# A change to a kernel

A Trainium2 kernel in raw Bass. Each change is traced through the code before it is run; then its result is given, and at the end why.

## The kernel

This version passes the check below. Parts that the changes do not touch are left out, as marked.

~~~python
import concourse.bass as bass
from concourse import mybir
from contextlib import ExitStack
fp32 = mybir.dt.float32
fp32r = mybir.dt.float32r
bf16 = mybir.dt.bfloat16
u32 = mybir.dt.uint32
ALU = mybir.AluOpType
ACT = mybir.ActivationFunctionType
AX = mybir.AxisListType
def flamingo(nc, a, out, scratch):
    P = 128
    B, S, D = a["x"].shape
    T = B * S
    NC = D // P
    HALF = T // 2
# ... lines 17 to 26 left out
    QB = a["L1_xattn_w_kc_q"].shape[2]
    QH = QB // 2
# ... lines 29 to 35 left out
    G2 = a["L1_ffn_Wk"].shape[1] // P
    HG = NH2 // G2
    E1 = a["L1_ffn_Wg"].shape[0]
    U0 = B * NC
# ... lines 40 to 42 left out
    with ctx:
        def sb(name, shape, dt=fp32, stack=ctx):
            return stack.enter_context(nc.sbuf_tensor(name, shape, dt))
        def sem(name):
            return ctx.enter_context(nc.semaphore(name))
# ... lines 48 to 66 left out
        PS = ctx.enter_context(nc.psum_tensor("PS", [P, 8, 512], fp32))
# ... lines 68 to 84 left out
        att0 = dict(D=sb("d0", [S, 3, HPC, S], stack=st), P=sb("p0", [S, 2, HPC, S], stack=st),
                    T=sb("pt0", [S, 2, HPC, S], stack=st), mx=sb("mx0", [S, 2, HPC], stack=st),
# ... lines 87 to 102 left out
                m["hs"] = sb(f"{tag}_hs", [P, NC, T], stack=stack)
# ... lines 104 to 119 left out
        HI = 4
# ... lines 121 to 124 left out
        kcq = sb("kcq", [P, HI, QB], stack=st2)
        wqr = sb("wqr", [QH, HI, 2, DC], stack=st2)
        wkr = sb("wkr", [DC, HI, DC], stack=st2)
        woh = sb("woh", [P, HI, NC, P], stack=st2)
# ... lines 129 to 137 left out
        rp = sb("rp", [QH, 2, 4, HALF], stack=st2)
        rr = sb("rr", [QH, 2, 2, HALF], stack=st2)
# ... lines 140 to 145 left out
        qb = sb("qb", [P, H1, S], fp32r, stack=st3)
# ... lines 147 to 163 left out
        R = sb("R", [P, NC, T], stack=st)
# ... lines 165 to 170 left out
        wq2 = sb("wq2", [P, NC, HG * P], stack=st2)
        wo2 = sb("wo2", [P, HG, D], stack=st2)
# ... lines 173 to 182 left out
        vg = sb("vg", [S, B, P], stack=st3)
        o2 = sb("o2", [P, HG, B, S], stack=st3)
        att2 = dict(D=sb("d2", [S, 3, HG, S], stack=st3), P=sb("p2", [S, 2, HG, S], stack=st3),
                    T=sb("pt2", [S, 2, HG, S], stack=st3), mx=sb("mx2", [S, 2, HG], stack=st3),
# ... lines 187 to 203 left out
        stage = sem("stage")
        ld_x, ld_in, ld_small = sem("ld_x"), sem("ld_in"), sem("ld_small")
        made = sem("made")
        gate_s = sem("gate_s")
        tr_pe, tr_act, tr_dve = sem("tr_pe"), sem("tr_act"), sem("tr_dve")
        NORMS = ("n0", "n1", "n2", "n3", "r0", "r1")
        ns = {k: sem(f"norm_{k}") for k in ("mean", "xc", "sq", "var", "sd", "rs")}
        p0 = {k: sem(f"l0_{k}") for k in ("q", "qe", "k", "v", "kx", "o", "vz")}
        ATT = ("s", "mx", "sub", "exp", "sum", "rec", "norm", "t", "pte", "pv", "pve")
        at = {k: sem(f"att_{k}") for k in ATT}
        RTR = ("lg", "lge", "top", "sig", "wt", "t", "te", "st", "x")
        ro0 = {k: sem(f"ro0_{k}") for k in RTR}
        ro2 = {k: sem(f"ro2_{k}") for k in RTR}
        def moe_sems(tag):
            s = {k: sem(f"{tag}_{k}") for k in ("gu", "sg", "act", "ah", "al", "d", "whi", "wlo", "hm", "hh", "hl")}
            s["ld"] = [sem(f"{tag}_ld{i}") for i in range(4)]
            s["sc"] = [sem(f"{tag}_sc{i}") for i in range(2)]
            return s
# ... lines 222 to 233 stand in the diff
        def end_stage(eng, turn):
            eng.drain().then_inc(stage, 1)
# ... lines 236 to 247 stand in the diff
        GH = H1 // 4
        LK, L0, L1_ = H1 - 3, H1 - 2, H1 - 1
        def latent_batches(eng, turn):
            turn(0, True, False)
            with eng.Fori(1, B - 1) as it:
                turn(it, False, False)
            turn(B - 1, False, True)
        def half(h):
            return slice(h * HALF, (h + 1) * HALF)
        def toks(b):
            return slice(b * S, (b + 1) * S)
        def tr_groups():
            for c in range(NC):
                for h in range(2):
                    yield ([(xtok[:, h * HB + j, c * P:(c + 1) * P], j * S, S) for j in range(HB)], P,
                           xT[:, c, half(h)], HALF)
            for h in range(2):
                yield ([(ctok[:, h * HB + j, :], j * S, S) for j in range(HB)], DC, c0T[:, half(h)], HALF)
# ... lines 266 to 273 left out
        def _(sp):
# ... lines 275 to 289 left out
            def route_store(ro, rT, dst, E):
                sp.wait_ge(ro["te"], 2)
# ... lines 292 to 295 left out
            def load_slice(m, ms, v, slot, first, gate, up, down, weights=None, halves=False):
# ... lines 297 to 301 left out
                ld = ms["ld"][slot]
                sp.dma_start(m["wf"][:, slot, 0:2, :], gate).then_inc(ld, 16)
                sp.dma_start(m["wf"][:, slot, 2:4, :], up).then_inc(ld, 16)
                if halves:
                    sp.dma_start(m["wf"][:, slot, 4, :], down[:, 0, :]).then_inc(ld, 16)
                    sp.dma_start(m["wf"][:, slot, 5, :], down[:, 1, :]).then_inc(ld, 16)
                else:
                    sp.dma_start(m["wf"][:, slot, 4:6, :], down).then_inc(ld, 16)
                if weights is not None:
                    sp.dma_start(m["wb"][:, slot, :], weights).then_inc(ld, 16)
            gu0 = a["L0_ffn_gate_up_proj"].rearrange("e (c p) n -> e p c n", p=P)
            dn0 = a["L0_ffn_down_proj"].rearrange("e (j p) (m n) -> e j p m n", p=P, n=P)
            def load0(it, first):
                for j in range(2 * SL0):
                    ex = it * 2 + j // SL0
                    k = j % SL0
                    if k == 0:
                        if not first:
                            sp.wait_ge(ms0["hm"], ex - 1)
                        sp.dma_start(m0["sc"][:, j // SL0, :],
                                     scratch[bass.ds(ex, 1), :].to_broadcast([P, T])).then_inc(ms0["sc"][j // SL0], 16)
# ... lines 323 to 327 left out
            with sp.Fori(1, E0 // 2) as it:
                load0(it, False)
            for k in range(SL0):
                load_slice(m0, ms0, E0 * SL0 + k, k, False,
# ... lines 332 to 339 stand in the diff
            wkr_d = a["L1_xattn_W_kr"].rearrange("h p r -> p h r")
            wo1 = a["L1_xattn_Wo"].rearrange("(o p) (h k) -> p h o k", p=P, k=P)
# ... lines 342 to 360 stand in the diff
                sp.dma_start(tab[0:KL, KT - 1, :], src[KP * (KT - 1):SK, :]).then_inc(xb["tab"], 16)
            def load_keys(b):
                cb = a["ctx_512"][bass.ds(b, 1), :, :]
                sp.dma_start(kin[:, 0:KT - 1, :],
                             cb[:, 0:KP * (KT - 1), :].rearrange("o (t p) d -> p (o t) d", p=KP)).then_inc(xb["ld"], 16)
                sp.dma_start(kin[0:KL, KT - 1, :],
                             cb[:, KP * (KT - 1):SK, :].rearrange("o p d -> p (o d)")).then_inc(xb["ld"], 16)
            load_keys(0)
            with sp.Fori(1, B) as it:
# ... lines 370 to 392 stand in the diff
            wg1 = a["L1_ffn_Wg"].rearrange("e (c p) n -> e p c n", p=P)
            wu1 = a["L1_ffn_Wu"].rearrange("e (c p) n -> e p c n", p=P)
            wd1 = a["L1_ffn_Wd"].rearrange("e p (m n) -> e p m n", n=P)
            def load1(it, first):
                for j in range(4):
                    v = it * 4 + j
                    load_slice(m1, ms1, v, j, first, wg1[v], wu1[v], wd1[v],
                               scratch[bass.ds(v + E0, 1), :].to_broadcast([P, T]))
            load1(0, True)
            with sp.Fori(1, E1 // 4) as it:
# ... lines 403 to 413 left out
        def _(pool):
# ... lines 415 to 435 left out
            def normalise(m, n0, u):
                pool.wait_ge(at["rec"], n0 + u + 1)
                if u >= 2:
                    pool.wait_ge(at["t"], n0 + u - 1)
                pool.tensor_tensor(m["P"][:, u % 2], m["D"][:, u % 3],
                                   m["sm"][:, u % 3, :, None].to_broadcast([S, HPC, S]), ALU.mult).then_inc(at["norm"], 1)
            def expand(u):
                b, c = u // NC, u % NC
                if u >= 4:
                    pool.wait_ge(at["pv"], u - 3)
# ... lines 446 to 465 left out
            def scaled_low(ex, slot, first):
# ... lines 467 to 469 left out
                pool.tensor_tensor(moe0["hl"][:, slot], moe0["hs"][:], moe0["hh"][:, slot].bitcast(fp32),
# ... lines 471 to 479 left out
            with pool.Fori(1, E0 // 2) as it:
# ... lines 481 to 483 left out
            for t in range(ST_MOE0, ST_XA):
                end_stage(pool, t)
            with pool.Fori(0, NA) as it:
                for u in range(2 * HI):
                    pool.wait_ge(xa["rp"], it * (8 * HI) + 4 * u + 4)
                    if u >= 2:
# ... lines 490 to 496 stand in the diff
                hs = slice(4 * q, 4 * q + 4)
                pool.tensor_copy(qb[:, hs, :], qs[:, bass.ds(b, 1), hs, :].rearrange("p o h s -> p (o h) s")).then_inc(xb["qb"], 1)
            def rotate_keys(b, n):
                def pairs(t):
# ... lines 501 to 504 left out
                if n == 0:
                    pool.wait_ge(xb["ld"], b * 32 + 32)
                    pool.wait_ge(xb["tab"], 64)
                    pool.tensor_tensor(pairs(kt2[:, :, 0:HH]), pairs(kin[:, :, HH:DC]), twice(ksin[:, :, 0:H2]), ALU.mult).then_inc(xb["k1"], 1)
                elif n == 1:
                    pool.tensor_tensor(pairs(kt2[:, :, HH:DC]), pairs(kin[:, :, 0:HH]), twice(ksin[:, :, H2:HH]), ALU.mult).then_inc(xb["k1"], 1)
                elif n == 2:
                    pool.wait_ge(xb["k1"], b * 3 + 2)
                    pool.tensor_tensor(pairs(kin), pairs(kin), twice(kcos), ALU.mult).then_inc(xb["k1"], 1)
                else:
                    pool.wait_ge(xb["k1"], b * 3 + 3)
                    pool.tensor_tensor(kr2[:], kin[:, :, None, :].to_broadcast([KP, KT, 2, DC]),
                                       kt2[:, :, None, :].to_broadcast([KP, KT, 2, DC]), ALU.add).then_inc(xb["kr"], 1)
# ... lines 518 to 542 left out
            latent_batches(pool, latent_pool)
            end_stage(pool, ST_XB)
            for t in range(ST_N3, ST_F):
                end_stage(pool, t)
            with pool.Fori(0, G2) as it:
# ... lines 548 to 554 stand in the diff
                for j in range(4):
                    low_weights(moe1, ms1, it * 4 + j, j, first)
            low1(0, True)
            with pool.Fori(1, E1 // 4) as it:
                low1(it, False)
# ... lines 560 to 563 left out
        def _(act):
# ... lines 565 to 571 left out
            def norm(t, src):
                s, n = ns, 2 * NORMS.index(t)
                for h in range(2):
# ... lines 575 to 579 left out
                    act.activation(sq[:, :, half(h)], inp[:, :, half(h)], ACT.Square).then_inc(s["sq"], 1)
                for h in range(2):
                    act.wait_ge(s["var"], n + h + 1)
                    act.activation(rstd[:, half(h)], PS[:, 2 + h, 0:HALF], ACT.Sqrt, bias=epsc[:, 0:1]).then_inc(s["sd"], 1)
            norm("n0", None)
            end_stage(act, ST_N0)
            for c in range(NC):
                for h in range(2):
                    act.wait_ge(p0["q"], c * 2 + h + 1)
                    act.activation(q0T[:, c, half(h)], PS[:, c * 2 + h, 0:HALF], ACT.Copy).then_inc(p0["qe"], 1)
# ... lines 590 to 594 left out
            def exps(m, n0, u, scale):
                act.wait_ge(at["sub"], n0 + u + 1)
                act.activation(m["D"][:, u % 3], m["D"][:, u % 3], ACT.Exp, scale=scale).then_inc(at["exp"], 1)
            def keep_transposed(m, n0, u):
                act.wait_ge(at["t"], n0 + u + 1)
                if u >= 2:
                    act.wait_ge(at["pv"], n0 + u - 1)
                act.activation(m["T"][:, u % 2].rearrange("p (k h) s -> p k (h s)", k=2), PS[0:S, 4:6, 0:4 * S],
                               ACT.Copy).then_inc(at["pte"], 1)
            def keep0(u):
                act.wait_ge(at["pv"], u + 1)
                act.activation(o0T[:, u % NC, toks(u // NC)], PS[:, 6 + u % 2, 0:S], ACT.Copy).then_inc(at["pve"], 1)
# ... lines 607 to 619 left out
            for h in range(2):
                act.wait_ge(ro0["t"], h + 1)
                act.activation(rT0[:, half(h)], PS[0:E0, 2 + h, 0:HALF], ACT.Copy).then_inc(ro0["te"], 1)
            end_stage(act, ST_RT0)
            def high_weights(m, ms, v, slot, turn, first, each):
                act.wait_ge(ms["ld"][slot], turn * each)
# ... lines 626 to 649 left out
            def scaled_high(ex, slot, first):
# ... lines 651 to 653 left out
                act.activation(moe0["hh"][:, slot], moe0["hs"][:], ACT.Copy).then_inc(ms0["hh"], 1)
# ... lines 655 to 663 left out
            with act.Fori(1, E0 // 2) as it:
# ... lines 665 to 667 left out
            end_stage(act, ST_MOE0)
            end_stage(act, ST_RES0)
            norm("n2", None)
            end_stage(act, ST_N2)
            with act.Fori(0, NA) as it:
                for h in range(HI):
                    bq = 2 * (h % 2)
                    act.wait_ge(xa["t"], it * HI + h + 1)
                    act.activation(wqhT[:, h].rearrange("p c k -> p (c k)"), PS[:, bq, 0:D], ACT.Copy).then_inc(xa["te"], 1)
                    act.activation(wohT[:, h], PS[:, bq, D:2 * D], ACT.Copy).then_inc(xa["te"], 1)
                    act.wait_ge(xa["f"], it * HI + h + 1)
                    act.activation(wp[:, h].rearrange("p c n -> p (c n)"), PS[0:QH, 4 + bq, 0:2 * P], ACT.Copy).then_inc(xa["fe"], 1)
                for s in range(2 * HI + 3):
                    if s < 2 * HI:
                        act.wait_ge(xa["qh"], it * (2 * HI) + s + 1)
                        if s >= 2:
                            act.wait_ge(xa["qb"], it * (2 * HI) + s - 1)
                        act.activation(qhk[:, s % 2], PS[:, s % 2, 0:HALF], ACT.Copy).then_inc(xa["qhe"], 1)
                    u = s - 3
                    if u >= 0:
                        act.wait_ge(xa["qp"], it * (2 * HI) + u + 1)
                        dst = qs[:, (u % 2) * HB:(u % 2) * HB + HB, bass.ds(it * HI + u // 2, 1), :]
                        act.activation(dst[0:DC].rearrange("p b o s -> p (b o) s"),
                                       PS[0:DC, 6 + u % 2, 0:HALF].rearrange("p (b s) -> p b s", s=S), ACT.Copy).then_inc(xa["qhi"], 1)
# ... lines 692 to 698 stand in the diff
                act.activation(kth[:, g * 4 * KP:g * 4 * KP + n], PS[:, KBANK[g], 0:n], ACT.Copy).then_inc(xb["kth"], 1)
            def exp_part(b, h, g):
                if g == 0:
                    act.wait_ge(xb["mx"], b * H1 + h + 1)
                n = KB if g < 2 else SK - 2 * KB
                act.activation(pr[h % 2][:, g * KB:g * KB + n], PS[0:S, (3 * h + g) % 4, 0:n], ACT.Exp, bias=nmx[:, h % 4:h % 4 + 1],
                               accum_out=sums[:, h % 4, g:g + 1]).then_inc(xb["ex"], 1)
            def high_group(b, h, g, first):
                act.wait_ge(xb["t"], b * NP + 3 * h + g + 1)
                if h % 4 == 0 and g == 0 and not (first and h < 8):
                    act.wait_ge(xb["pv"], b * (4 * GH) + h - 4)
                act.activation(pth[:, (h // 4) % 2, 4 * g:4 * g + 4, h % 4, :],
                               PS[0:KP, 5 + (3 * h + g) % 2, 0:4 * S].rearrange("p (t s) -> p t s", s=S), ACT.Copy).then_inc(xb["ph"], 1)
            def keep_context(b, q, turn, first):
                act.wait_ge(xb["pv"], b * (4 * GH) + 4 * q + 4)
# ... lines 714 to 717 left out
            def latent_act(b, first, last):
                for h in range(H1):
                    if h % 4 == 0:
                        if h >= 8:
                            keep_context(b, h // 4 - 2, b, first)
                        elif not first:
                            keep_context(b - 1, h // 4 + 2, b, first)
                    if 1 <= h <= 4:
                        if h == 1:
                            act.wait_ge(xb["kr"], b + 1)
                        if not first:
                            act.wait_ge(xb["pv"], b * (4 * GH) - 4 + h)
# ... lines 730 to 750 left out
            end_stage(act, ST_XB)
            norm("n3", None)
            end_stage(act, ST_N3)
            norm("r0", hT)
            end_stage(act, ST_R0)
            for n in range(2 * G2):
                act.wait_ge(fs["k"], n + 1)
                act.activation(k2[:, n // 2, half(n % 2)], PS[:, n, 0:HALF], ACT.Copy)
            end_stage(act, ST_KV)
            for n in range(2 * G2):
                act.wait_ge(fs["sw"], n + 1)
                act.activation(ksw[:, n // 2, half(n % 2)], PS[:, n, 0:HALF], ACT.Copy).then_inc(fs["swe"], 1)
            for b in range(B):
                act.wait_ge(fs["v"], b + 1)
                act.activation(v2[:, b, :], PS[0:S, b, :], ACT.Copy)
            end_stage(act, ST_KR)
            with act.Fori(0, G2) as it:
                for s in range(B + 3):
                    if s < B:
                        exps(att2, it * B + U0, s, SCALE1)
                    if 2 <= s < B + 2:
                        keep_transposed(att2, it * B + U0, s - 2)
                    if s >= 3:
                        u = s - 3
# ... lines 775 to 781 stand in the diff
            act.activation(sc2[:], PS[0:S, 0, 0:B * E1].rearrange("p (b e) -> p b e", e=E1), ACT.Sigmoid).then_inc(ro2["sig"], 1)
            act.activation(moe1["hh"][:, 0], h1[:], ACT.Copy).then_inc(ms1["hh"], 1)
            for h in range(2):
                act.wait_ge(ro2["t"], h + 1)
                act.activation(rT2[:, half(h)], PS[0:E1, 2 + h, 0:HALF], ACT.Copy).then_inc(ro2["te"], 1)
# ... lines 787 to 789 left out
            with act.Fori(1, E1 // 4) as it:
# ... lines 791 to 803 left out
        def _(dve):
# ... lines 805 to 809 left out
            def norm(t, src, dst, w=None):
# ... lines 811 to 817 left out
                for h in range(2):
                    dve.wait_ge(s["sd"], n + h + 1)
                    dve.reciprocal(sq[:, 0, half(h)], rstd[:, half(h)]).then_inc(s["rs"], 1)
# ... lines 821 to 835 left out
            def shift(m, n0, u):
                banks = PS[0:S, 2 * (u % 2):2 * (u % 2) + 2, 0:4 * S].rearrange("p k (h s) -> p k h s", h=4)
                dve.wait_ge(at["s"], n0 + u + 1)
                dve.tensor_reduce(m["mx"][:, u % 2].rearrange("p (k h) -> p k h", k=2), banks, AX.X, ALU.max).then_inc(at["mx"], 1)
                dve.wait_ge(at["mx"], n0 + u + 1)
                if u >= 3:
                    dve.wait_ge(at["norm"], n0 + u - 2)
                dve.tensor_tensor(m["D"][:, u % 3].rearrange("p (k h) s -> p k h s", k=2), banks,
                                  m["mx"][:, u % 2].rearrange("p (k h) -> p k h", k=2)[:, :, :, None].to_broadcast([S, 2, 4, S]),
                                  ALU.subtract).then_inc(at["sub"], 1)
            def inverse_sum(m, n0, u):
                dve.wait_ge(at["exp"], n0 + u + 1)
                dve.tensor_reduce(m["mx"][:, u % 2], m["D"][:, u % 3], AX.X, ALU.add).then_inc(at["sum"], 1)
                dve.wait_ge(at["sum"], n0 + u + 1)
                dve.reciprocal(m["sm"][:, u % 3], m["mx"][:, u % 2]).then_inc(at["rec"], 1)
# ... lines 851 to 888 left out
            def product(m, ms, n, k, first, slot=None, q=None):
# ... lines 890 to 894 left out
                else:
                    dve.tensor_tensor(m["aw"][:, k % 2], m["sg"][:, k % 2], PS[:, 2 * (k % 2) + 1, 0:HALF], ALU.mult).then_inc(ms["act"], 1)
                    dve.wait_ge(ms["act"], n + 1)
                    dve.tensor_tensor(m["act"][:, k % 4], m["aw"][:, k % 2], m["wb"][:, slot, half(q)], ALU.mult).then_inc(ms["aw"], 1)
# ... lines 899 to 914 left out
                dve.tensor_tensor(moe0["hs"][:], hT[:], moe0["sc"][:, slot:slot + 1, :].to_broadcast([P, NC, T]),
                                  ALU.mult).then_inc(ms0["hm"], 1)
            def moe0_turn(it, first, last=False):
                for e in range(2):
                    v = it * (2 * SL0) + e * SL0
                    slices(moe0, ms0, v, 1, first and e == 0, False)
                    if last and e == 1:
                        dve.wait_ge(ms0["hl"], E0)
                        dve.tensor_copy(moe0["hs"][:], hT[:]).then_inc(ms0["hm"], 1)
# ... lines 924 to 939 left out
            with dve.Fori(0, NA) as it:
                for h in range(HI):
                    bq = 2 * (h % 2)
                    dve.wait_ge(xa["t"], it * HI + h + 1)
                    dve.tensor_copy(wqrT[:, h].rearrange("p c k -> p (c k)"), PS[0:DC, bq + 1, 0:QB]).then_inc(xa["td"], 1)
                    dve.tensor_copy(wkrT[:, h], PS[0:DC, bq + 1, None, QB:QB + DC].to_broadcast([DC, 2, DC])).then_inc(xa["td"], 1)
                    dve.wait_ge(xa["f"], it * HI + h + 1)
                    dve.tensor_copy(w2x[:, bass.ds(it * HI + h, 1), :].rearrange("p o n -> p (o n)"),
                                    PS[:, 5 + bq, 0:D]).then_inc(xa["fd"], 1)
                dve.wait_ge(xa["rope"], 64)
                for u in range(2 * HI + 2):
                    if u < 2 * HI:
                        dve.wait_ge(xa["qb"], it * (2 * HI) + u + 1)
                        if u >= 2:
                            dve.wait_ge(xa["rr"], it * (4 * HI) + 2 * u - 2)
# ... lines 955 to 957 left out
                        o = [rp[:, u % 2, n].rearrange("p (b s) -> p b s", s=S) for n in range(4)]
                        dve.tensor_tensor(o[0], lo, cosl, ALU.mult).then_inc(xa["rp"], 1)
                        dve.tensor_tensor(o[1], hi, sinl, ALU.mult).then_inc(xa["rp"], 1)
                        dve.tensor_tensor(o[2], hi, cosh, ALU.mult).then_inc(xa["rp"], 1)
                        dve.tensor_tensor(o[3], lo, sinh, ALU.mult).then_inc(xa["rp"], 1)
                    w = u - 2
                    if w >= 0:
                        dve.wait_ge(xa["qlo"], it * (2 * HI) + w + 1)
                        dst = qs[:, (w % 2) * HB:(w % 2) * HB + HB, bass.ds(it * HI + w // 2, 1), :]
                        dve.tensor_tensor(dst[DC:P].rearrange("p b o s -> p (b o) s"),
# ... lines 968 to 974 stand in the diff
                cols = slice(g * 4 * KP, g * 4 * KP + n)
                dve.tensor_tensor(ktl[:, cols], PS[:, KBANK[g], 0:n], kth[:, cols].bitcast(fp32), ALU.subtract).then_inc(xb["ktl"], 1)
                if g == 0:
                    dve.wait_ge(xb["ktl"], b * 3 + 1)
                    dve.tensor_copy(kth[:, SK:SKP], kth[:, 0:2]).then_inc(xb["pad"], 1)
                    dve.tensor_copy(ktl[:, SK:SKP], ktl[:, 0:2]).then_inc(xb["pad"], 1)
            def inverse(b, h):
                dve.wait_ge(xb["ex"], b * NP + 3 * h + 3)
                dve.tensor_reduce(tsum[:, h % 4:h % 4 + 1], sums[:, h % 4], AX.X, ALU.add).then_inc(xb["sum"], 1)
# ... lines 984 to 997 left out
            def latent_residual(b):
                dve.wait_ge(xb["pr"], b * NC + NC)
                for c in range(NC):
                    dst = xT[:, c, bass.ds(b * S, S)]
                    dve.scalar_tensor_tensor(dst, PS[:, 4, c * S:(c + 1) * S], gates[:, 1:2], dst, ALU.mult, ALU.add)
# ... lines 1003 to 1034 left out
            dve.tensor_copy(R[:], hT[:])
            end_stage(dve, ST_R0)
            end_stage(dve, ST_KV)
            dve.wait_ge(fs["tab"], 64)
            cos2, sin2, ssin, scos = (rope2[:, n, None, :].to_broadcast([P, B * G2, S]) for n in range(4))
            def v3(t):
                return t[:].rearrange("p g (b s) -> p (g b) s", s=S)
            dve.wait_ge(fs["swe"], 2 * G2)
            dve.tensor_tensor(v3(tk), v3(k2), cos2, ALU.mult).then_inc(fs["m"], 1)
            dve.tensor_tensor(v3(kr), v3(ksw), ssin, ALU.mult).then_inc(fs["m"], 1)
            dve.wait_ge(fs["m"], 2)
            dve.tensor_tensor(kr[:], kr[:], tk[:], ALU.add).then_inc(fs["m"], 1)
            dve.wait_ge(fs["m"], 3)
            dve.tensor_tensor(v3(tk), v3(ksw), scos, ALU.mult).then_inc(fs["m"], 1)
            dve.tensor_tensor(v3(kR), v3(k2), sin2, ALU.mult).then_inc(fs["m"], 1)
            dve.wait_ge(fs["m"], 5)
            dve.tensor_tensor(kR[:], kR[:], tk[:], ALU.add).then_inc(fs["m"], 1)
            end_stage(dve, ST_KR)
            cq, sn = (rope2[:, n, None, :].to_broadcast([P, HB, S]) for n in range(2))
            with dve.Fori(0, G2) as it:
                for n in range(2 * HG):
                    h, q = n // 2, n % 2
                    dve.wait_ge(fs["q"], it * (2 * HG) + n + 1)
                    src = PS[:, n % 8, 0:HALF].rearrange("p (b s) -> p b s", s=S)
                    dve.tensor_tensor(qc2[:, q * HB:(q + 1) * HB, h, :], src, cq, ALU.mult).then_inc(fs["qc"], 1)
                    dve.tensor_tensor(qs2[:, q * HB:(q + 1) * HB, h, :], src, sn, ALU.mult).then_inc(fs["qc"], 1)
                softmax_units(att2, it * B + U0, B)
# ... lines 1062 to 1069 stand in the diff
            dve.wait_ge(ro["sig"], 1)
            dve.tensor_tensor(lg2[:], sc2[:], ebias[:, None, :].to_broadcast([S, B, E1]), ALU.add).then_inc(ro["lge"], 1)
            dve.wait_ge(ro["lge"], 1)
            for b in range(B):
                dve.max(m82[:, b], lg2[:, b]).then_inc(ro["top"], 1)
# ... lines 1075 to 1082 left out
            dve.tensor_reduce(ws2[:], wf2[:], AX.X, ALU.add).then_inc(ro["x"], 1)
# ... lines 1084 to 1091 left out
            with dve.Fori(1, E1 // 4) as it:
# ... lines 1093 to 1096 left out
            for c in range(NC):
                for h in range(2):
                    n = 2 * c + h
                    dve.tensor_tensor(R[:, c, half(h)], R[:, c, half(h)], PS[:, 4 + n, 0:HALF], ALU.add).then_inc(fin, 1)
# ... lines 1101 to 1106 left out
        def _(pe):
# ... lines 1108 to 1247 left out
            with pe.Fori(1, E0 // 2) as it:
                slices(moe0, ms0, it * (2 * SL0), 2 * SL0, False, (it * 2, 0))
            slices(moe0, ms0, E0 * SL0, SL0, False, (E0, 0), final=True)
            end_stage(pe, ST_MOE0)
            end_stage(pe, ST_RES0)
# ... lines 1253 to 1260 stand in the diff
                        pe.wait_ge(xa["td"], it * (2 * HI) + 2 * h - 2)
                    for c in range(NC):
                        pe.transpose(PS[:, bq, c * P:(c + 1) * P], wqh[:, h, c * P:(c + 1) * P], ident[:])
                        pe.transpose(PS[:, bq, D + c * P:D + (c + 1) * P], woh[:, h, c, :], ident[:])
# ... lines 1265 to 1270 stand in the diff
                        pe.wait_ge(xa["fe"], it * HI + h - 1)
                        pe.wait_ge(xa["fd"], it * HI + h - 1)
                    for c in range(2):
# ... lines 1274 to 1281 stand in the diff
                        if s >= 2:
                            pe.wait_ge(xa["qhe"], it * (2 * HI) + s - 1)
                        for c in range(NC):
                            last = mm(PS[:, s % 2, 0:HALF], wqhT[:, h, c, :], hT[:, c, half(q)], start=(c == 0), stop=(c == NC - 1))
                        last.then_inc(xa["qh"], 1)
                    u = s - 1
                    if 0 <= u < 2 * HI:
# ... lines 1289 to 1294 stand in the diff
                        last.then_inc(xa["qb"], 1)
                    u = s - 2
                    if u >= 0:
                        pe.wait_ge(xa["rr"], it * (4 * HI) + 2 * u + 2)
                        if u >= 2:
                            pe.wait_ge(xa["qst"], it * (2 * HI) + u - 1)
                            pe.wait_ge(xa["qhi"], it * (2 * HI) + u - 1)
# ... lines 1302 to 1308 stand in the diff
                for t in range(4):
                    n = KP if 4 * g + t < KT - 1 else KL
                    last_ = pe.transpose(PS[:, KBANK[g], t * KP:t * KP + n],
                                         kr2[0:n, 4 * g + t].rearrange("p a d -> p (a d)"), ident[0:n, 0:n])
                last_.then_inc(xb["kt"], 1)
# ... lines 1314 to 1316 left out
            def score_part(b, h, g, first=False):
                k = 3 * h + g
                if h % 4 == 0 and g == 0:
                    pe.wait_ge(xb["qb"], b * GH + h // 4 + 1)
# ... lines 1321 to 1323 left out
                mm(bank, qb[:, h, :], kth[:, g * KB:(g + 1) * KB], start=True, stop=False)
                mm(bank, qb[:, h, :], ktl[:, g * KB:(g + 1) * KB], start=False, stop=True).then_inc(xb["s"], 1)
# ... lines 1326 to 1335 left out
            def values(b, q, t, first):
# ... lines 1337 to 1346 left out
                if t % 3 == 2:
                    last_.then_inc(xb["pv"], 1)
# ... lines 1349 to 1396 left out
            pe.wait_ge(fs["ldk"], 48)
            for n in range(2 * G2):
# ... lines 1399 to 1401 left out
                last.then_inc(fs["k"], 1)
            end_stage(pe, ST_KV)
            for n in range(2 * G2):
                mm(PS[:, n, 0:HALF], swap[:], k2[:, n // 2, half(n % 2)], start=True, stop=True).then_inc(fs["sw"], 1)
            for b in range(B):
                pe.wait_ge(fs["swe"], b + 1)
                for c in range(NC):
                    last = mm(PS[0:S, b, :], h1[:, c, toks(b)], wv2[:, c, :], start=(c == 0), stop=(c == NC - 1))
                last.then_inc(fs["v"], 1)
            end_stage(pe, ST_KR)
            with pe.Fori(0, G2) as it:
                pe.wait_ge(fs["ldq"], it * 16 + 16)
                for n in range(2 * HG):
                    h, q = n // 2, n % 2
                    if n >= 8:
                        pe.wait_ge(fs["qc"], it * (4 * HG) + 2 * (n - 8) + 2)
                    for c in range(NC):
                        last = mm(PS[:, n % 8, 0:HALF], wq2[:, c, h * P:(h + 1) * P], h1[:, c, half(q)], start=(c == 0), stop=(c == NC - 1))
                    last.then_inc(fs["q"], 1)
                pe.wait_ge(fs["qc"], it * (4 * HG) + 4 * HG)
                pe.wait_ge(fs["vg"], it + 1)
                def scores2(u):
                    if u >= 2:
                        pe.wait_ge(at["sub"], it * B + U0 + u - 1)
                    kc = kr[:, :, toks(u)][:, bass.ds(it, 1), :].rearrange("p o s -> p (o s)")
                    ks = kR[:, :, toks(u)][:, bass.ds(it, 1), :].rearrange("p o s -> p (o s)")
# ... lines 1428 to 1433 left out
                    last.then_inc(at["s"], 1)
                def values2(u):
                    pe.wait_ge(at["pte"], it * B + U0 + u + 1)
                    if u >= 1:
                        pe.wait_ge(at["pve"], it * B + U0 + u)
                    for k in range(2):
                        last = mm(PS[:, 6 + k, 0:4 * S], vg[:, u, :], att2["T"][:, u % 2, 4 * k:4 * k + 4, :].rearrange("p h s -> p (h s)"),
                                  start=True, stop=True)
                    last.then_inc(at["pv"], 1)
                for s in range(B + 3):
# ... lines 1444 to 1447 left out
                    if 2 <= s < B + 2:
                        transpose_unit(att2, it * B + U0, s - 2)
                pe.wait_ge(at["pve"], it * B + U0 + B)
                pe.wait_ge(fs["ldo"], it * 16 + 16)
                for c in range(NC):
                    for q in range(2):
                        for h in range(HG):
# ... lines 1455 to 1461 stand in the diff
            end_stage(pe, ST_RT1)
            pe.wait_ge(ms1["hl"], 1)
            open_sums()
            slices(moe1, ms1, 0, 4, True, None)
            with pe.Fori(1, E1 // 4) as it:
# ... lines 1467 to 1475 left out
def kernel(**inputs):
# ... lines 1477 to 1479 left out
    def rope(length, dim, theta=10000.0):
# ... lines 1481 to 1483 left out
    B, S, D = inputs["x"].shape
    SK, DC = inputs["ctx_512"].shape[1:]
    QB = inputs["L1_xattn_w_kc_q"].shape[2]
    sq_, cq_ = (np.repeat(t, 2, axis=-1).T for t in rope(S, QB))
# ... lines 1488 to 1506 left out
~~~

## The check

Each version is built for the chip and then run in the instruction-level simulator with its race detector on. The run must end, and the outputs must be finite and agree with the reference within bounds. A version can fail by a data race, a semaphore race, a deadlock, NaN or inf, wrong values, a read of memory that it has not written, or a refusal by the build. The simulator fills memory that was never written with NaN and refuses most reads of bytes that still belong to an earlier tile. The race detector takes semaphore waits and drains, with what follows from them, as order. Queue order serves between TensorE's matmuls and transposes, except in the row-tile case below; on another engine it does not order a compute instruction's write after an earlier compute instruction's read, whatever the distance. It also counts as data races, when nothing orders them, two engines on one PSUM bank and 32-partition quadrant, reads included; two matmuls from different row tiles of one tiling mode into one bank and quadrant; and two Pool instructions in which different Q7 cores both read or both write the same 16 partitions, the cores being counted from each operand's start partition. A wait on an engine's compute instruction covers its earlier compute instructions. Most reads of SBUF or PSUM bytes last written under another tensor's name are refused, padding included.

## Change 1, to the kernel above

~~~diff
--- before.py
+++ after.py
@@ -222,12 +222,12 @@
         ms0, ms1 = moe_sems("m0"), moe_sems("m1")
         ms1["aw"] = sem("m1_aw")
         ms0["aw"] = ms0["act"]
-        xa = {k: sem(f"xa_{k}") for k in ("ld", "rope", "t", "te", "td", "f", "fe", "fd", "qh", "qhe", "qb", "rp", "rr", "qp",
+        xa = {k: sem(f"xa_{k}") for k in ("ld", "ldc", "rope", "t", "te", "td", "f", "fe", "fd", "qh", "qhe", "qb", "rp", "rr", "qp",
                                           "qlo", "qhi", "qst")}
         xb = {k: sem(f"xb_{k}") for k in ("ld", "tab", "z", "k1", "kr", "kvh", "kvl", "kt", "kth", "ktl", "pad", "qb", "s",
                                           "m3", "mx", "ex", "sum", "rec", "nrm", "t", "ph", "pl", "pv", "cx", "pr")}
         fs = {k: sem(f"f_{k}") for k in ("ldk", "tab", "k", "sw", "swe", "v", "m",
-                                         "ldq", "ldo", "vg", "q", "qc", "o")}
+                                         "ldq", "ldo", "vg", "q", "qc", "o", "oa")}
         fin, fo_t, fo_e, stored = sem("fin"), sem("fo_t"), sem("fo_e"), sem("stored")
         block = ctx.enter_context(nc.Block())
         ENG = 5
@@ -236,12 +236,10 @@
             eng.wait_ge(stage, turn * ENG)
         ST_TR, ST_N0, ST_PROJ0, ST_ATT0, ST_OUT0, ST_N1, ST_RT0, ST_MOE0, ST_RES0, ST_N2 = range(1, 11)
         NA = H1 // HI
-        ST_XA = ST_N2 + 1
-        ST_XB = ST_XA + NA
+        ST_XA, ST_XB = ST_N2 + 1, ST_N2 + 2
         ST_N3 = ST_XB + 1
         ST_R0, ST_KV, ST_KR = ST_N3 + 1, ST_N3 + 2, ST_N3 + 3
-        ST_F = ST_KR + 1
-        ST_R1 = ST_F + G2
+        ST_F, ST_R1 = ST_KR + 1, ST_KR + 2
         ST_RT1, ST_MOE1, ST_FIN, ST_STORE = ST_R1 + 1, ST_R1 + 2, ST_R1 + 3, ST_R1 + 4
         KBANK = (4, 0, 1)
         NP = 3 * H1
@@ -332,8 +330,7 @@
                            a["L0_ffn_shared_gate_w"].rearrange("(c p) n -> p c n", p=P)[:, :, k * P:(k + 1) * P],
                            a["L0_ffn_shared_up_w"].rearrange("(c p) n -> p c n", p=P)[:, :, k * P:(k + 1) * P],
                            a["L0_ffn_shared_down_w"].rearrange("(j p) (m n) -> j p m n", p=P, n=P)[k])
-            for t in range(ST_MOE0, ST_XA):
-                end_stage(sp, t)
+            end_stage(sp, ST_MOE0)
             wq1 = a["L1_xattn_Wq"].rearrange("(h p) d -> p h d", p=P)
             kcq_d = a["L1_xattn_w_kc_q"].rearrange("h p q -> p h q")
             wqr_d = a["L1_xattn_W_qr"].rearrange("h (c p) r -> p h c r", p=QH)
@@ -342,19 +339,28 @@
             kv_d = a["L1_xattn_w_kc_kv"].rearrange("h p d -> p h d")
             for n in range(4):
                 sp.dma_start(ropeq[:, n, :], a["rope_q"][n]).then_inc(xa["rope"], 16)
-            with sp.Fori(0, NA) as it:
-                sp.wait_ge(stage, (it + ST_XA - 1) * ENG)
-                hs = bass.ds(it * HI, HI)
+            def load_projections(t):
+                hs = bass.ds(t * HI, HI)
                 sp.dma_start(wqh[:], wq1[:, hs, :]).then_inc(xa["ld"], 16)
-                sp.dma_start(kcq[:], kcq_d[:, hs, :]).then_inc(xa["ld"], 16)
+                for n in range(2):
+                    sp.dma_start(woh[:, :, n, :], wo1[:, hs, n, :]).then_inc(xa["ld"], 16)
                 for n in range(2):
                     sp.dma_start(wqr[:, :, n, :], wqr_d[:, hs, n, :]).then_inc(xa["ld"], 16)
                 sp.dma_start(wkr[:], wkr_d[:, hs, :]).then_inc(xa["ld"], 16)
                 for n in range(2):
-                    sp.dma_start(woh[:, :, n, :], wo1[:, hs, n, :]).then_inc(xa["ld"], 16)
                     sp.dma_start(kckv[:, :, n, :], kv_d[:, hs, :]).then_inc(xa["ld"], 16)
-                sp.drain().then_inc(stage, 1)
-            sp.wait_ge(stage, (ST_XA + NA - 1) * ENG)
+            def load_kcq(t):
+                sp.dma_start(kcq[:], kcq_d[:, bass.ds(t * HI, HI), :]).then_inc(xa["ldc"], 16)
+            load_projections(0)
+            load_kcq(0)
+            end_stage(sp, ST_RES0)
+            end_stage(sp, ST_N2)
+            with sp.Fori(1, NA) as it:
+                sp.wait_ge(xa["f"], it * HI)
+                load_projections(it)
+                sp.wait_ge(xa["qb"], it * (2 * HI))
+                load_kcq(it)
+            end_stage(sp, ST_XA)
             sp.wait_ge(xb["z"], 5)
             for tab, src in ((kcos, a["rope_kcos"]), (ksin, a["rope_ksin"])):
                 sp.dma_start(tab[:, 0:KT - 1, :], src[0:KP * (KT - 1), :].rearrange("(t p) d -> p t d", p=KP)).then_inc(xb["tab"], 16)
@@ -370,23 +376,29 @@
                 sp.wait_ge(xb["kvl"], it * 4)
                 load_keys(it)
             end_stage(sp, ST_XB)
-            for t in range(ST_N3, ST_KV):
-                end_stage(sp, t)
             sp.dma_start(wk2[:], a["L1_ffn_Wk"].rearrange("(c p) n -> p c n", p=P)).then_inc(fs["ldk"], 16)
             sp.dma_start(wv2[:], a["L1_ffn_Wv"].rearrange("(c p) n -> p c n", p=P)).then_inc(fs["ldk"], 16)
             sp.dma_start(swap[:], a["swap_halves"]).then_inc(fs["ldk"], 16)
             for n in range(4):
                 sp.dma_start(rope2[:, n, :], a["rope_f"][n]).then_inc(fs["tab"], 16)
+            wq2_d = a["L1_ffn_Wq"].rearrange("(c p) n -> p c n", p=P)
+            wo2_d = a["L1_ffn_Wo"].rearrange("(g h p) n -> g p h n", p=P, h=HG)
+            def load_wq2(t):
+                sp.dma_start(wq2[:], wq2_d[:, :, bass.ds(t * (HG * P), HG * P)]).then_inc(fs["ldq"], 16)
+            def load_wo2(t):
+                sp.dma_start(wo2[:], wo2_d[t]).then_inc(fs["ldo"], 16)
+            load_wq2(0)
+            load_wo2(0)
+            for t in range(ST_N3, ST_KV):
+                end_stage(sp, t)
             end_stage(sp, ST_KV)
             end_stage(sp, ST_KR)
-            wq2_d = a["L1_ffn_Wq"].rearrange("(c p) n -> p c n", p=P)
-            wo2_d = a["L1_ffn_Wo"].rearrange("(g h p) n -> g p h n", p=P, h=HG)
-            with sp.Fori(0, G2) as it:
-                sp.wait_ge(stage, (it + ST_F - 1) * ENG)
-                sp.dma_start(wq2[:], wq2_d[:, :, bass.ds(it * (HG * P), HG * P)]).then_inc(fs["ldq"], 16)
-                sp.dma_start(wo2[:], wo2_d[it]).then_inc(fs["ldo"], 16)
-                sp.drain().then_inc(stage, 1)
-            sp.wait_ge(stage, (ST_F + G2 - 1) * ENG)
+            with sp.Fori(1, G2) as it:
+                sp.wait_ge(fs["q"], it * (2 * HG))
+                load_wq2(it)
+                sp.wait_ge(fs["o"], it * 4)
+                load_wo2(it)
+            end_stage(sp, ST_F)
             end_stage(sp, ST_R1)
             route_store(ro2, rT2, scratch[E0:E0 + E1, :], E1)
             end_stage(sp, ST_RT1)
@@ -490,7 +502,7 @@
                         pool.wait_ge(xa["qp"], it * (2 * HI) + u - 1)
                     pool.tensor_tensor(rr[:, u % 2, 0], rp[:, u % 2, 0], rp[:, u % 2, 1], ALU.subtract).then_inc(xa["rr"], 1)
                     pool.tensor_tensor(rr[:, u % 2, 1], rp[:, u % 2, 2], rp[:, u % 2, 3], ALU.add).then_inc(xa["rr"], 1)
-                end_stage(pool, it + ST_XA)
+            end_stage(pool, ST_XA)
             for t in (kin, kcos, ksin, pr[0][:, SK:], pr[1][:, SK:]):
                 pool.memset(t, 0.0).then_inc(xb["z"], 1)
             def queries(b, q):
@@ -548,7 +560,7 @@
                 pool.tensor_copy(vg[:], v2[:, :, bass.ds(it * P, P)]).then_inc(fs["vg"], 1)
                 for u in range(B):
                     normalise(att2, it * B + U0, u)
-                end_stage(pool, it + ST_F)
+            end_stage(pool, ST_F)
             for t in range(ST_R1, ST_MOE1):
                 end_stage(pool, t)
             def low1(it, first):
@@ -692,7 +704,7 @@
                         if u >= 2:
                             act.wait_ge(xa["qst"], it * (2 * HI) + u - 1)
                         act.activation(qlo[DC:P, u % 2], PS[DC:P, 6 + u % 2, 0:HALF], ACT.Copy).then_inc(xa["qlo"], 1)
-                end_stage(act, it + ST_XA)
+            end_stage(act, ST_XA)
             def high_keys(b, g):
                 act.wait_ge(xb["kt"], b * 3 + g + 1)
                 n = 4 * KP if g < 2 else 3 * KP + KL
@@ -775,7 +787,7 @@
                         act.wait_ge(at["pv"], it * B + U0 + u + 1)
                         act.activation(o2[:, :, u, :].rearrange("p (k h) s -> p k h s", k=2),
                                        PS[:, 6:8, 0:4 * S].rearrange("p k (h s) -> p k h s", h=4), ACT.Copy).then_inc(at["pve"], 1)
-                end_stage(act, it + ST_F)
+            end_stage(act, ST_F)
             norm("r1", R)
             end_stage(act, ST_R1)
             act.wait_ge(ro2["lg"], 1)
@@ -968,7 +980,7 @@
                                           PS[DC:P, 6 + w % 2, 0:HALF].rearrange("p (b s) -> p b s", s=S),
                                           qlo[DC:P, w % 2].bitcast(fp32).rearrange("p (b s) -> p b s", s=S),
                                           ALU.subtract).then_inc(xa["qst"], 1)
-                end_stage(dve, it + ST_XA)
+            end_stage(dve, ST_XA)
             def low_keys(b, g):
                 dve.wait_ge(xb["kth"], b * 3 + g + 1)
                 n = 4 * KP if g < 2 else 3 * KP + KL
@@ -1062,8 +1074,8 @@
                 for c in range(NC):
                     for h in range(2):
                         dve.wait_ge(fs["o"], it * 4 + c * 2 + h + 1)
-                        dve.tensor_tensor(R[:, c, half(h)], R[:, c, half(h)], PS[:, 2 * c + h, 0:HALF], ALU.add)
-                end_stage(dve, it + ST_F)
+                        dve.tensor_tensor(R[:, c, half(h)], R[:, c, half(h)], PS[:, 2 * c + h, 0:HALF], ALU.add).then_inc(fs["oa"], 1)
+            end_stage(dve, ST_F)
             norm("r1", R, h1, 1)
             end_stage(dve, ST_R1)
             ro = ro2
@@ -1253,8 +1265,8 @@
             norm("n2", xT)
             end_stage(pe, ST_N2)
             with pe.Fori(0, NA) as it:
-                pe.wait_ge(xa["ld"], it * 144 + 144)
-                for h in range(HI):
+                pe.wait_ge(xa["ld"], it * 128 + 128)
+                def turn_weights(h):
                     bq = 2 * (h % 2)
                     if h >= 2:
                         pe.wait_ge(xa["te"], it * (2 * HI) + 2 * h - 2)
@@ -1265,6 +1277,8 @@
                     for c in range(2):
                         pe.transpose(PS[0:DC, bq + 1, c * QH:(c + 1) * QH], wqr[:, h, c, :], ident[0:QH, 0:QH])
                     pe.transpose(PS[0:DC, bq + 1, QB:QB + DC], wkr[:, h, :], ident[0:DC, 0:DC]).then_inc(xa["t"], 1)
+                def fold_weights(h):
+                    bq = 2 * (h % 2)
                     pe.wait_ge(xa["te"], it * (2 * HI) + 2 * h + 2)
                     pe.wait_ge(xa["td"], it * (2 * HI) + 2 * h + 2)
                     if h >= 2:
@@ -1274,8 +1288,12 @@
                         mm(PS[0:QH, 4 + bq, c * P:(c + 1) * P], wqrT[:, h, c, :], wkrT[:, h].rearrange("p a d -> p (a d)"),
                            start=True, stop=True)
                     mm(PS[:, 5 + bq, 0:D], kckv[:, h].rearrange("p a d -> p (a d)"), wohT[:, h], start=True, stop=True).then_inc(xa["f"], 1)
-                pe.wait_ge(xa["fe"], it * HI + HI)
-                pe.wait_ge(xa["fd"], it * HI + HI)
+                turn_weights(0)
+                for h in range(HI):
+                    if h + 1 < HI:
+                        turn_weights(h + 1)
+                    fold_weights(h)
+                pe.wait_ge(xa["ldc"], it * 16 + 16)
                 for s in range(2 * HI + 2):
                     if s < 2 * HI:
                         h, q = s // 2, s % 2
@@ -1289,6 +1307,9 @@
                         pe.wait_ge(xa["qhe"], it * (2 * HI) + u + 1)
                         if u >= 2:
                             pe.wait_ge(xa["rp"], it * (8 * HI) + 4 * u - 4)
+                        elif u == 0:
+                            pe.wait_ge(xa["fe"], it * HI + HI)
+                            pe.wait_ge(xa["fd"], it * HI + HI)
                         for c in range(2):
                             last = mm(PS[0:QH, 2 + 2 * (u % 2) + c, 0:HALF], kcq[:, u // 2, c * QH:(c + 1) * QH], qhk[:, u % 2],
                                       start=True, stop=True)
@@ -1302,7 +1323,9 @@
                         for c in range(2):
                             last = mm(PS[:, 6 + u % 2, 0:HALF], wp[:, u // 2, c, :], rr[:, u % 2, c], start=(c == 0), stop=(c == 1))
                         last.then_inc(xa["qp"], 1)
-                end_stage(pe, it + ST_XA)
+                pe.wait_ge(xa["qst"], it * (2 * HI) + 2 * HI)
+                pe.wait_ge(xa["qhi"], it * (2 * HI) + 2 * HI)
+            end_stage(pe, ST_XA)
             def turn_keys(b, g):
                 if g == 0:
                     pe.wait_ge(xb["kr"], b + 1)
@@ -1455,7 +1478,8 @@
                             last = mm(PS[:, 2 * c + q, 0:HALF], wo2[:, h, c * P:(c + 1) * P],
                                       o2[:, h, q * HB:(q + 1) * HB, :].rearrange("p b s -> p (b s)"), start=(h == 0), stop=(h == HG - 1))
                         last.then_inc(fs["o"], 1)
-                end_stage(pe, it + ST_F)
+                pe.wait_ge(fs["oa"], it * 4 + 4)
+            end_stage(pe, ST_F)
             norm("r1", None)
             end_stage(pe, ST_R1)
             route(ro2, h1, wr, E1, wn2)
~~~

### Trace

1. Hunks in order.
- Semaphores: `xa` gains `"ldc"`, and `fs` gains `"oa"`.
- Stage numbers: XA takes one stage instead of NA, and F takes one instead of G2.
- SP, XA: the rope, projection and `kcq` loads move to just after ST_MOE0. Later turns wait on `xa["f"]` and `xa["qb"]`.
- SP, FFN: `wk2`, `wv2`, `swap`, `rope2`, `wq2` and `wo2` load just after ST_XB. Later turns wait on `fs["q"]` and `fs["o"]`.
- Pool, ACT, DVE and PE: `end_stage` leaves both loops (XA and F).
- DVE: the residual add into `R` increments `fs["oa"]`.
- PE, XA: the count is 128 per turn, the weight work splits into `turn_weights` and `fold_weights`, the `fe`/`fd` wait moves to u == 0, and final `qst`/`qhi` waits are added.
- PE, F: a final wait on `fs["oa"]` is added.

2. Stage counts. SP's former `range(ST_MOE0, ST_XA)` covered MOE0, RES0 and N2. It now ends those three separately and then XA once. Each of the other four engines ends XA once and F once. With ENG = 5, every `turn * ENG` is met by one increment per engine per stage. The counts agree.

3. SP counts in XA. `load_projections` issues 1 (`wqh`) + 2 (`woh`) + 2 (`wqr`) + 1 (`wkr`) + 2 (`kckv`) = 8 DMAs, so 128, matching `it * 128 + 128`. `kcq` gives 16, matching `ldc`. Can turn 1's increments satisfy turn 0's wait? Turn 1's loads wait for `f >= 4`, which PE raises only after passing `ld >= 128`. That `f` comes from fold 3, issued after all four turns, and a wait on it covers the reads of `wqh`, `woh`, `wqr`, `wkr` and `kckv`. `kcq` is reloaded at `qb >= 8`, after all its reads. Both close.

4. Early loads against stack reuse. After ST_MOE0 every engine has drained its MOE0 work. Whether RES0 or N2 touches bytes under the `st2` tensors depends on omitted allocations and DVE lines. The same holds for the FFN loads after ST_XB. The printed `wq2`/`wo2` are in `st2` and `vg`/`o2` in `st3`, and nothing printed shows an overlap with a live tensor.

5. PE's new order in XA is turn 0, turn 1, fold 0, turn 2, fold 1, turn 3, fold 2, fold 3. Can it deadlock? Turn 2 needs `te >= 2` and `td >= 2`, which ACT and DVE give from `t >= 1`. Fold 0 then raises `f`, which lets ACT reach h = 1. Turn 3 needs `te >= 4`, given after `f >= 1` and `t >= 2`, both already issued. Fold 3 needs `te >= 8` and `fe >= 2`. No cycle appears.

6. XA PSUM. Turn 0 uses banks 0/1, turn 1 uses 2/3, fold 0 uses 4/5, fold 1 uses 6/7. At s = 0 bank 0 is written again. Its ACT read for h = 2 is covered by fold 3's `te >= it*8+8`, and bank 1 by `td`. At s = 1, u = 0 writes banks 2/3 after the full `fe` and `fd`. At u = 1, banks 4/5 rely on the same wait. Bank 6 follows at s = 2. Ordered.

7. XA turn boundary.
- PE's last `qp` needs `qhe` 8 and `rr` 16. It then waits for `qst` 8 and `qhi` 8. `qst` covers DVE's reads of banks 2 to 7, and `qhi` with `qlo` (through `qst`) covers ACT's. Banks 0 to 7 are free.
- `wqhT`, `wp`, `wqrT`, `wkrT` and `wohT` are rewritten behind `t` or `f` of the new turn, which cover PE's older reads.
- `rp[0]` is rewritten behind the new `qb`. PE had waited for `rr` 16, so Pool's reads are covered.
- `rr[0]` is rewritten behind the new `rp`, hence behind PE's old `qp`.
- `qlo` is rewritten behind the new `qp`, hence behind the old `qst`.
- `qs` and `w2x` use new head indices.
XA closes.

8. F loop, PE and SP. `wq2` is reloaded at `q >= it*2*HG`, after every projection has read it. `wo2` is reloaded at `o >= it*4`, with NC*2 = 4 increments per turn as the passing wait `it * 4 + c * 2 + h + 1` implies. Banks 0 to 3 are released by `oa >= it*4+4`. Banks 4 to 7 are released by the full `pve`, since ACT's `pte` copies come earlier. `qc2` and `qs2` are rewritten behind the new `fs["q"]`, which covers the old scores. `o2` and `att2["T"]` are rewritten behind ACT's waits for the new turn, whose chain runs through DVE to PE's new projections. `m["P"]` is rewritten behind the new `rec`, whose chain passes the same PE projections.

9. F loop, Pool. The body is `pool.tensor_copy(vg[:], v2[:, :, bass.ds(it * P, P)]).then_inc(fs["vg"], 1)`, followed by `normalise` for u in range(B). Line 547 is the `Fori` and line 548 is the copy, so no wait stands between them. Who reads `vg`? PE's `values2(u)`: `mm(PS[:, 6 + k, 0:4 * S], vg[:, u, :], ...)`.
Is the old read finished when turn 1's copy starts? Pool's last waits in turn 0 are in `normalise(B-1)`: `rec >= U0 + B`, and for u >= 2 `t >= U0 + B - 2`. With B = 4 as an example, these are `rec >= U0 + 4` and `t >= U0 + 2`. PE's `values2(3)` waits for `pte >= U0 + 4`, which needs transpose 3, which needs the very `norm` that Pool raises last. So that `vg[:, 3, :]` read starts only after Pool's last instruction of the turn, and nothing makes Pool wait for it.
Before, `end_stage(pool, it + ST_F)` supplied that order.

10. Could another edge order it? `vg` is whole and single-buffered (`[S, B, P]`), so turn 1's copy writes all B slices. PE's wait on `fs["vg"]` orders only the read after the write. PE's new `oa` wait holds PE, not Pool. Does the loop run twice? `pe.wait_ge(fs["swe"], b + 1)` for b < B against 2*G2 increments requires B <= 2*G2. The shapes are not printed, but B above 2 means G2 >= 2, and `latent_batches` has a middle loop over 1..B-1. A second turn is therefore expected.

11. Weighing. XA appears sound. The unseen allocations in step 4 are only a possibility. The unordered pair on `vg`, Pool's write in turn it+1 against PE's `values2` reads of turn it, lacks an edge on every schedule when G2 > 1, and Pool reaches the copy early. The copy completes without PE, so it is not a hang. Overwritten values could follow too, but the race detector meets the pair itself. The forecast is a data race on `vg`.

Verdict before the run: it fails with a data race (chance of passing: 4 in 100).

### Result

The version failed with a data race.

~~~text
RaceCondition: Single-core race (core 0)
WRITE(vg) without proper synchronization with prior op READ(vg) which is PE instruction #5798, but this WRITE is only synchronized with PE instructions through #5796.
Prior Instruction I-9620 :  PE Matmult out=[dt.float32@PS_set+3584:[[4096, 128], [1, 400]]] in=[dt.float32@pt2_set+1200:[[1600, 100], [1, 400]], dt.float32@vg_set+640:[[1024, 100], [1, 128]]] start_tensor_calc=True stop_tensor_calc=True tile_size=(128, 128) tile_position=(0, 0)  update:S[att_pv]++1
Current Instruction I-1224 :  PL TensorCopy out=[dt.float32@vg_set:[[1024, 100], [1, 1024]]] in=[dt.float32@v2_set:R[Pool_tmp_1229][[4096, 100], [512, 8], [1, 128]]]  update:S[f_vg]++1
~~~

## Trying a fix

Step 9 found this pair. PE #5798 is `values2(5)` at k = 1: offset 640 is 5 * 128, and PS+3584 is bank 7. Pool's copy I-1224 is ordered only through #5796. The copy needs a wait for the previous turn's last `at["pv"]`, the count `it * B + U0`.

~~~diff
--- before.py
+++ after.py
@@ -558,4 +558,5 @@
                 end_stage(pool, t)
             with pool.Fori(0, G2) as it:
+                pool.wait_ge(at["pv"], it * B + U0)
                 pool.tensor_copy(vg[:], v2[:, :, bass.ds(it * P, P)]).then_inc(fs["vg"], 1)
                 for u in range(B):
~~~

`values2` raises `at["pv"]` once per unit after U0 raises in layer 0, so the wait covers every old read of `vg`. At `it` = 0 it is already met. Later, PE reaches that count from `norm` values Pool has already raised, so no cycle forms. The other buffers of the F loop are ordered through PE's new projections. The remaining risk is a hidden fault in left-out lines after this point, which seems small. Chance of passing: 90 in 100.

The patched version passed the check.

The run confirms that the wait removes the reported race and that no other fault shows in the check; it was not run on a chip. It cures the fault. It asks for exactly the count that the last old reader raises, and gives up the overlap of the whole copy with `values2`. The forecast put the other buffers behind "PE's new projections", but `wq2` and `wo2` rest on SP's waits on `fs["q"]` and `fs["o"]`.

## Why change 1 failed

The deciding rule comes from the check's terms: semaphore waits and drains, with what follows from them, are what orders different engines, and a wait held by the reader does not by itself hold back the writer's next write. In the passing kernel `end_stage(pool, it + ST_F)` stood inside the loop, so Pool could not start the next turn before PE had drained. The change moved it behind the loop and gave Pool no wait in its place.

A chip could be harmed (not run): the Trainium skill's architecture overview says engines run in parallel and synchronize only through semaphores. Unit 7's read even depends on Pool's last `norm`.

The trace in hindsight. Step 9 decided it. Its B = 4 was marked as an example; the message gives B = 8 (1024 / 128), with the same outcome. Step 10 inferred a second turn from B <= 2*G2, and the message confirms it with G2 = 4 (512 / 128).

Step 4 left the early loads open because allocations and DVE lines are left out. The patched version keeps those loads, which settles that doubt for the check only. The XA reasoning of steps 3 and 5 to 7 and the other F-loop edges of step 8 are consistent with that pass.

To carry over. When a per-turn stage barrier leaves a loop, list every buffer and PSUM bank that the next turn writes again, and find a wait on the writing engine (for its own earlier accesses an explicit drain serves too) that covers, directly or through a chain of waits, the previous turn's last access by each engine and DMA; between TensorE's matmuls and transposes queue order serves, except in the row-tile case. A wait held by the reader does not serve by itself; it can only be a link in a chain on which the writer waits.
